# A change to a kernel

A Trainium2 kernel in raw Bass. Each change is traced through the code before it is run; then its result is given, and at the end why.

## The kernel

This version passes the check below. Parts that the changes do not touch are left out, as marked.

~~~python
from contextlib import ExitStack
import itertools
import concourse.bass as bass
from concourse import mybir
from concourse.alu_op_type import AluOpType as ALU
F32 = mybir.dt.float32
BF16 = mybir.dt.bfloat16
ACT = mybir.ActivationFunctionType
AX = mybir.AxisListType.X
P = 128
B, S, D = 4, 256, 256
T = B * S
# ... lines 13 to 24 left out
HT = NT // 2
# ... lines 26 to 56 left out
    def tick(self, name, *event, by=1):
        assert (name, *event) not in self.found, (name, event)
        sem = self.sem(name)
        self.count[sem.name] = self.count.get(sem.name, 0) + by
        self.found[(name, *event)] = self.count[sem.name]
        return sem, by
    def landed(self, name, *event):
        return self.tick(name, *event, by=16)
    def at(self, name, *event):
        return self.sem(name), self.table[(name, *event)] if self.table else 1
class Engine:
    def __init__(self, engine):
        self.engine, self.passed = engine, {}
    def wait_ge(self, sem, value):
        if self.passed.get(sem.name, 0) < value:
            self.engine.wait_ge(sem, value)
            self.passed[sem.name] = value
def row_layout():
    at, rows = 0, {}
# ... lines 76 to 92 left out
        self.psum = ctx.enter_context(nc.psum_tensor("psum", [P, 8 * 512], F32))
        self.bank = [self.psum[:, b * 512:(b + 1) * 512] for b in range(8)]
        self.free = {b: [] for b in range(8)}
        self.X = sb("X", [P, NT, D])
# ... lines 97 to 100 left out
        self.ident = sb("ident", [P, P])
# ... lines 102 to 114 left out
        self.at = 0
    def place(self, *shape, dt=F32):
        n = 1
        for d in shape:
            n *= d
        words = n if dt == F32 else (n + 1) // 2
        words += -words % 16
        v = self.arena[:, self.at:self.at + words]
        self.at += words
        assert self.at <= ARENA, self.at
        if dt != F32:
            v = v.bitcast(dt)
        v = v[:, 0:n]
        if len(shape) == 2:
            v = v.rearrange("p (a b) -> p a b", a=shape[0])
        elif len(shape) == 3:
            v = v.rearrange("p (a b c) -> p a b c", a=shape[0], b=shape[1])
        elif len(shape) == 4:
            v = v.rearrange("p (a b c d) -> p a b c d", a=shape[0], b=shape[1], c=shape[2])
        return v
    def row(self, name):
        at, n = ROWS[name]
# ... lines 137 to 139 left out
    def bank_ready(self, b):
        for event in self.free[b]:
            self.pe.wait_ge(*self.s.at(*event))
def table_act(k, which, tag, after=()):
# ... lines 144 to 150 left out
    for _ in beside:
# ... lines 152 to 154 left out
def stats_dve(k, tag, t, *written):
    for event in written:
        k.dve.wait_ge(*k.s.at(*event))
    k.nc.vector.bn_stats(k.stats[:, t, :], k.X[:, t, :]).then_inc(*k.s.tick("bn_stats", tag, t))
def deviation_dve(k, tag, h):
    nc, at, tick = k.nc, k.s.at, k.s.tick
# ... lines 161 to 187 left out
    k.free[banks[0]] = [("xT_a", tag, h)]
    k.free[banks[1]] = [("xT_v", tag, h)]
def turned_act(k, tag, h, banks):
    k.act.wait_ge(*k.s.at("xT_ps", tag, h))
    k.nc.scalar.copy(k.xT[:, 0, h * HALF:(h + 1) * HALF], k.bank[banks[0]]).then_inc(*k.s.tick("xT_a", tag, h))
# ... lines 193 to 224 left out
        k.at = 0
# ... lines 226 to 232 left out
        self.V, self.E = k.place(NI, HALF), k.place(NI, HALF)
# ... lines 234 to 254 left out
def mamba_sp(k, m):
# ... lines 256 to 262 left out
    for h in range(2):
        nc.sync.dma_start(k.X[:, 4 * h:4 * h + 4, :], k.io["x"][:, 4 * h:4 * h + 4, :]).then_inc(*landed(f"x_in{h}"))
    nc.sync.dma_start(k.cT[:, :], k.io["cT"]).then_inc(*landed("cT_in"))
def constants_act(k, m):
# ... lines 267 to 270 left out
    nc.scalar.dma_start(k.ident[:, :], k.io["ident"]).then_inc(*landed("ident_in"))
# ... lines 272 to 275 left out
    nc, tick = k.nc, k.s.tick
# ... lines 277 to 281 left out
def mamba_pool(k, m):
    nc, pool, at, tick = k.nc, k.pool, k.s.at, k.s.tick
    pool.wait_ge(*at("ident_in"))
    n = m.NBC
    nc.gpsimd.tensor_tensor(m.row, k.ident[:, 0:n], k.ident[:, n:2 * n], ALU.add).then_inc(*tick("sel", 0))
    pool.wait_ge(*at("sel", 0))
    nc.gpsimd.tensor_tensor(m.row, m.row, k.ident[:, 2 * n:3 * n], ALU.add).then_inc(*tick("sel", 1))
# ... lines 289 to 323 left out
    nc, pe, at, tick, bank = k.nc, k.pe, k.s.at, k.s.tick, k.bank
# ... lines 325 to 424 left out
    k.free[0], k.free[1] = [("dBu", m.UNITS - 1, 0), ("Bs", m.UNITS - 1)], [("Cs", m.UNITS - 1)]
    k.free[2], k.free[3] = [("scan", m.UNITS - 1, 0)], [("scan", m.UNITS - 1, 1)]
    k.free[6], k.free[7] = [("x_m", 2)], [("x_m", 3)]
def mamba_act(k, m):
    nc, act, at, tick, bank = k.nc, k.act, k.s.at, k.s.tick, k.bank
# ... lines 430 to 434 left out
    def low(h):
# ... lines 436 to 438 left out
        nc.scalar.copy(m.low[96:96 + m.RANK, :], bank[m.bank_x[h]][96:96 + m.RANK, :]).then_inc(*tick("low", h))
# ... lines 440 to 448 left out
        nc.scalar.activation(m.E, m.E, ACT.Exp, scale=-1.0).then_inc(*tick("sp_exp", h))
# ... lines 450 to 466 left out
    for s in range(m.UNITS):
        h, n = s // NSTATE, s % NSTATE
        if shared_out(s):
# ... lines 470 to 472 left out
            nc.scalar.copy(m.Bs, bank[m.bank_B]).then_inc(*tick("Bs", s))
# ... lines 474 to 476 left out
        nc.scalar.copy(m.Cs[:, s % 2, :], bank[m.bank_C]).then_inc(*tick("Cs", s))
# ... lines 478 to 484 left out
        if s == 4:
# ... lines 486 to 488 left out
            nc.scalar.activation(m.gate, k.xn[:, :, :], ACT.Silu).then_inc(*tick("gate"))
# ... lines 490 to 503 left out
    nc, dve, at, tick, bank = k.nc, k.dve, k.s.at, k.s.tick, k.bank
# ... lines 505 to 631 left out
        k.at = HIGH
        self.gu = k.place(nf, 2, DC, P)
        self.down = k.place(nf, D)
        self.H = k.place(nf, T)
        self.G = k.place(2, HALF)
# ... lines 637 to 645 left out
    nc, pe, at, tick, bank = k.nc, k.pe, k.s.at, k.s.tick, k.bank
# ... lines 647 to 650 left out
    for f, (_, w) in enumerate(FB):
# ... lines 652 to 668 left out
        for f, (_, w) in enumerate(FB):
# ... lines 670 to 672 left out
        k.free[b] = [("d_y", t)]
# ... lines 674 to 676 left out
    nc, act, at, tick = k.nc, k.act, k.s.at, k.s.tick
    if h == 0:
        table_act(k, ACT.Silu, "d")
    for f, (_, w) in enumerate(FB):
# ... lines 681 to 690 left out
def dense_dve(k, m, h, beside):
    nc, dve, at, tick = k.nc, k.dve, k.s.at, k.s.tick
    if h == 0:
        nc.vector.tensor_scalar(m.scale, k.row("down_s"), k.tg[:, 4:5], None, ALU.mult).then_inc(*tick("d_scale"))
    for f, (_, w) in enumerate(FB):
# ... lines 696 to 698 left out
        nc.vector.scalar_tensor_tensor(
            m.H[0:w, f, h * HALF:(h + 1) * HALF], k.bank[1 + n % 2 * 2][0:w, :], k.col("up_s", f)[0:w, :],
            m.G[0:w, n % 2, :], ALU.mult, ALU.mult).then_inc(*tick("d_mul", n))
# ... lines 702 to 717 left out
def dense_pool(k, m, h, beside):
    nc, pool, at, tick = k.nc, k.pool, k.s.at, k.s.tick
    for f in range(len(FB)):
        step(beside)
    for t in range(HT * h, HT * h + HT):
        pool.wait_ge(*at("d_y", t))
        nc.gpsimd.tensor_tensor(k.X[:, t, :], k.X[:, t, :], m.Y[:, t % 2, :], ALU.add).then_inc(*tick("x_d", t))
# ... lines 725 to 735 left out
        k.at = 0
        self.W = k.place(2, 3 * HD + P + D)
# ... lines 738 to 755 left out
def attention1_sp(k, m, passes):
    if passes[0] == 0:
        mamba_left(k, k.sp)
    for N in passes:
# ... lines 760 to 763 left out
        k.nc.sync.dma_start(m.W[:, N % 2, :], k.io["w1"][N % m.NH]).then_inc(*k.s.landed(f"a1_w{N % 2}", N))
# ... lines 765 to 767 left out
    nc, bank = k.nc, k.bank
# ... lines 769 to 782 left out
    k.free[b] = [("a1_R", N, q)]
# ... lines 784 to 789 left out
    k.free[7] = [("a1_Min", N)]
# ... lines 791 to 799 left out
        k.free[b] = [("a1_in", N, q)]
def a1_projected_act(k, m, N, q):
    act, at, nc = k.act, k.s.at, k.nc
# ... lines 803 to 809 left out
    nc.scalar.copy(m.R[:, N % 3, q, :, :], v).then_inc(*k.s.tick("a1_R", N, q))
# ... lines 811 to 823 left out
    nc, dve, at, tick = k.nc, k.dve, k.s.at, k.s.tick
# ... lines 825 to 904 left out
    for _ in range(4):
# ... lines 906 to 914 left out
    nc, pe, at, tick, bank = k.nc, k.pe, k.s.at, k.s.tick, k.bank
# ... lines 916 to 924 left out
        k.free[w] = [("a1_E", u)]
# ... lines 926 to 942 left out
        k.free[4] = [("a1_Z", u)]
# ... lines 944 to 952 left out
        k.free[5] = [("x_a1", u)]
# ... lines 954 to 978 left out
    nc, act, at, tick, bank = k.nc, k.act, k.s.at, k.s.tick, k.bank
# ... lines 980 to 1011 left out
def attention1_dve(k, m, beside):
    nc, dve, at, tick, bank = k.nc, k.dve, k.s.at, k.s.tick, k.bank
# ... lines 1014 to 1048 left out
    for u in range(m.UNITS):
# ... lines 1050 to 1059 left out
        elif not first and N + 3 < m.PASSES:
# ... lines 1061 to 1073 left out
def attention1_left(k, eng):
    eng.wait_ge(*k.s.at("x_a1", 63))
# ... lines 1076 to 1081 stand in the diff
        self.NS = (HALF * keep + experts * (P - 1)) // P
        self.S, self.Q = 32, HT * keep
        E, S = experts, self.S
        k.at = 29056
# ... lines 1086 to 1088 left out
        k.at = 29952
        self.W = k.place(E * 768)
        k.at = 29952
        self.Yg = [None, k.place(self.Q, D)]
        k.at = 15488
        self.Yg[0] = k.place(6, D)
        k.at = 15488
# ... lines 1096 to 1098 left out
        k.at = 15488 + 6 * D
# ... lines 1100 to 1107 left out
        self.counts = [k.place((HT + 1) * E) for _ in range(2)]
        self.slot, self.rank, self.mine = k.place(2, HT, E), k.place(2, HT, E), k.place(2, HT, E)
        self.pos, self.second = k.place(2, self.Q), k.place(2, self.Q)
        self.offs = [self.whole(k, S, mybir.dt.int32) for _ in range(2)]
# ... lines 1112 to 1118 stand in the diff
        self.H, self.HT = k.place(2, P), k.place(2, P)
        self.Ys = k.place(self.YS, D)
        assert k.at <= FIRST, k.at
        k.at = 27424
# ... lines 1123 to 1126 left out
        self.regs = [[k.nc.tensor.alloc_register(f"{tag}_w{a}{i}") for i in range(8)] for a in range(2)]
        self.at_row = {}
# ... lines 1129 to 1134 stand in the diff
        h, i = divmod(n, self.NS)
        pair = (h * ((self.NS + 1) // 2) + i // 2) % (ring // 2)
        return pair, pair * 2 + i % 2
# ... lines 1138 to 1144 left out
def sorted_first_sp(k, m):
    nc, tag, E = k.nc, m.tag, m.experts
# ... lines 1147 to 1149 left out
    nc.sync.dma_start(m.Wsh, k.io["moe1"][E]).then_inc(*k.s.landed("e_wsh", tag))
    for g in range(0, E, 4):
        nc.sync.dma_start(m.W[:, g * 768:(g + 4) * 768].rearrange("p (n w) -> p n w", n=4),
                          k.io["moe1"][g:g + 4].rearrange("n p w -> p n w")).then_inc(*k.s.landed(f"e_wall{g // 4}", tag))
def sorted_rows_sp(k, m, h, i):
    two = m.pairs(h)[i]
    k.sp.wait_ge(*k.s.at(f"e_scatter{h}", m.tag, m.Q - 1))
    ring, first = m.place(two[0], m.RING)
    before = (m.pairs(0) + m.pairs(1))[:h * len(m.pairs(0)) + i][-(m.RING // 2):]
# ... lines 1159 to 1163 left out
def sorted_results_sp(k, m, h, i):
    two = m.pairs(h)[i]
    k.sp.wait_ge(*k.s.at("e_y", m.tag, two[-1]))
    ring, first = m.place(two[0], m.YS)
    k.nc.sync.dma_start(k.results[h][i * 2 * P:(i + 1) * 2 * P, :].rearrange("(p n) d -> p n d", n=2),
                        m.Ys[:, first:first + 2, :]).then_inc(*k.s.landed(f"e_ys{ring}", m.tag, two[0]))
def sorted_sp(k, m):
    pairs, ahead = len(m.pairs(0)), m.RING // 2 + 1
# ... lines 1172 to 1180 stand in the diff
    yield
    turn_pe(k, tag, h, pair(2))
# ... lines 1183 to 1192 left out
    mm.then_inc(*tick("e_logits", tag, h))
    k.free[b] = [("e_score", tag, h)]
# ... lines 1195 to 1202 stand in the diff
    mask, upto, every = m.maskb[:, h], m.steps[:, 0:P], m.steps[:, P:2 * P]
    nc.tensor.matmul(bank[b][:, 0:HT * E], upto, mask.rearrange("p t e -> p (t e)"), start=True, stop=False)
# ... lines 1205 to 1210 left out
    k.free[b] = [("e_counts", tag, h)]
    yield
def sorted_head_act(k, m, h, pair):
    nc, act, at, tick, bank, tag, E = k.nc, k.act, k.s.at, k.s.tick, k.bank, m.tag, m.experts
    yield
    yield
    turned_act(k, tag, h, pair(2))
    yield
# ... lines 1219 to 1228 stand in the diff
    tiles = slice(HT * h, HT * h + HT)
    ext, top, rep, score, cw, tot, mask = (v[:, tiles] for v in (m.ext, m.top, m.rep, m.score, m.cw, m.tot, m.mask))
# ... lines 1231 to 1247 left out
    dve.wait_ge(*at("e_pads", tag))
    after("ext")
# ... lines 1250 to 1256 stand in the diff
    for t in range(HT):
        mr = nc.vector.match_replace(rep[:, t, :], top[:, t, :], ext[:, t, :], BIG)
# ... lines 1259 to 1278 left out
    b = m.counts[h]
    upto, total = b[:, 0:HT * E].rearrange("p (t e) -> p t e", e=E), b[:, HT * E:(HT + 1) * E]
    segs, ends = m.segs[:, h], m.ends[h]
    dve.wait_ge(*at("e_counts", tag, h))
# ... lines 1283 to 1322 left out
def sorted_head_pool(k, m, h):
    nc, pool, at, tick, tag = k.nc, k.pool, k.s.at, k.s.tick, m.tag
    deviation_pool(k, tag, h)
    if h == 0:
        nc.gpsimd.memset(m.ext[:, :, m.experts:m.experts + 8 - m.keep], -BIG).then_inc(*tick("e_pads", tag))
# ... lines 1328 to 1340 stand in the diff
        if q % 2:
            yield
def steps_of(m, beside, step_of, shared):
    for n in range(2 * m.NS + 2):
        h = min(n // m.NS, 1)
        if n == m.NS:
# ... lines 1347 to 1351 left out
def sorted_pe(k, m, beside, last):
    nc, pe, at, tick, bank, tag, NS, E = k.nc, k.pe, k.s.at, k.s.tick, k.bank, m.tag, m.NS, m.experts
    total = 2 * NS
# ... lines 1355 to 1357 left out
    def turned(n):
        b = n % 2
        ring, place = m.place(n, m.RING)
        pe.wait_ge(*at(f"e_xr{ring}", tag, n - n % NS % 2))
        k.bank_ready(b)
        for c in range(DC):
            mm = nc.tensor.transpose(bank[b][:, c * P:(c + 1) * P], m.Xr[:, place, c * P:(c + 1) * P], k.ident[:, :])
        mm.then_inc(*tick("e_xt_ps", tag, n))
# ... lines 1366 to 1372 stand in the diff
        k.bank_ready(b)
        for g in range(0, E, 4):
            pe.wait_ge(*at(f"e_wall{g // 4}", tag))
        place = nc.tensor.snap(m.regs[i // 8 % 2][i % 8], min_val=0, max_val=(E - 1) * 768)
        m.at_row[n] = place
        for c in range(DC):
            mm = nc.tensor.matmul(bank[b][:, 0:D], m.xgT[:, n % 2, c, :], m.W[:, bass.ds(place + c * D, D)],
                                  start=c == 0, stop=c == DC - 1)
        mm.then_inc(*tick("e_up", tag, n))
# ... lines 1382 to 1396 stand in the diff
        turned(0)
# ... lines 1398 to 1412 left out
def sorted_act(k, m, beside, last):
    nc, act, at, tick, bank, tag, NS = k.nc, k.act, k.s.at, k.s.tick, k.bank, m.tag, m.NS
    total = 2 * NS
    def turned(n):
        act.wait_ge(*at("e_xt_ps", tag, n))
        if n >= 2:
            act.wait_ge(*at("e_up", tag, n - 2))
        nc.scalar.copy(m.xgT[:, n % 2, :, :], bank[n % 2][:, 0:D].rearrange("p (c t) -> p c t", c=DC)).then_inc(
# ... lines 1421 to 1434 stand in the diff
            step(beside[0])
# ... lines 1436 to 1449 left out
def sorted_dve(k, m, beside, last):
    nc, dve, at, tick, bank, tag, NS = k.nc, k.dve, k.s.at, k.s.tick, k.bank, m.tag, m.NS
    total = 2 * NS
    def mul(n):
        dve.wait_ge(*at("e_up", tag, n))
# ... lines 1455 to 1461 stand in the diff
        ring, place = m.place(n, m.YS)
        h, i = divmod(n, NS)
        pairs = m.pairs(0) + m.pairs(1)
# ... lines 1465 to 1471 stand in the diff
    def step_of(n):
# ... lines 1473 to 1483 left out
        for _ in range(2):
# ... lines 1485 to 1487 left out
def shared_pe(k, m, h, pair):
    nc, pe, at, tick, bank, tag = k.nc, k.pe, k.s.at, k.s.tick, k.bank, m.tag
    xT_wait(k, pe, tag, h)
    pe.wait_ge(*at("e_wsh", tag))
    for which in range(2):
        b = pair(0)[which]
        k.bank_ready(b)
        for c in range(DC):
            mm = nc.tensor.matmul(bank[b], m.Wsh[:, c * D + which * P:c * D + (which + 1) * P],
# ... lines 1497 to 1507 stand in the diff
                              start=True, stop=True)
# ... lines 1509 to 1512 left out
def shared_act(k, m, h, pair):
    k.act.wait_ge(*k.s.at("e_gate", m.tag, "shared", h))
    if h:
        k.act.wait_ge(*k.s.at("e_mul", m.tag, "shared", 0))
    k.nc.scalar.activation(m.Gs, k.bank[pair(0)[0]], ACT.Silu).then_inc(*k.s.tick("e_silu", m.tag, "shared", h))
    yield
def shared_dve(k, m, h, pair):
    nc, dve, at, tick, bank, tag = k.nc, k.dve, k.s.at, k.s.tick, k.bank, m.tag
    yield
    dve.wait_ge(*at("e_up", tag, "shared", h))
    dve.wait_ge(*at("e_silu", tag, "shared", h))
# ... lines 1524 to 1535 stand in the diff
def combined_landing(m, h, q):
    return (m.Yg[h][:, q, :], f"e_yg1{q // 2}", q | 1) if h else (m.Yg[h][:, q % m.RING, :], f"e_yg0{q % m.RING}", q)
def combined_pool(k, m, h):
    pool, at, tag = k.pool, k.s.at, m.tag
    for two in m.pairs(h)[-(m.YS // 2):]:
# ... lines 1541 to 1553 stand in the diff
    dve.wait_ge(*at("e_kw", tag, h))
    for q in range(m.Q):
        j, t = q // m.keep, HT * h + q // m.keep
        tile, name, last = combined_landing(m, h, q)
        dve.wait_ge(*at(name, tag, h, last))
        dve.wait_ge(*(at("x_e", tag, h, q - 1) if q % m.keep else at("x_e", tag, h, "shared", j)))
        nc.vector.scalar_tensor_tensor(k.X[:, t, :], tile, m.kw[:, h, q:q + 1], k.X[:, t, :],
                                       ALU.mult, ALU.add).then_inc(*tick("x_e", tag, h, q))
        if q % m.keep == m.keep - 1:
            stats_dve(k, nxt, t, ("x_e", tag, h, q))
        if q == m.Q - 1:
            deviation_dve(k, nxt, h)
        if q % 2 or (h == 0 and q % 4 == 0):
            yield
# ... lines 1568 to 1576 left out
        k.at = LAST
        self.W = k.place(self.SLOTS, 3, 256)
        self.wr = k.place(DC, experts)
        self.H, self.G = k.place(4, HALF), k.place(4, HALF)
# ... lines 1581 to 1588 left out
def moe_first_sp(k, m, router, weights):
    k.nc.sync.dma_start(m.wr[:, :, :], router).then_inc(*k.s.landed("e_wr", m.tag))
    for st in range(m.SLOTS):
        k.nc.sync.dma_start(m.W[:, st, :, :], weights[st]).then_inc(*k.s.landed(f"e_w{st}", m.tag, st))
def moe_sp(k, m, weights, steps):
    for st in steps:
        if st >= m.SLOTS:
            k.sp.wait_ge(*k.s.at("e_out", m.tag, st - m.SLOTS, 1))
            slot = st % m.SLOTS
            k.nc.sync.dma_start(m.W[:, slot, :, :], weights[st % m.total]).then_inc(*k.s.landed(f"e_w{slot}", m.tag, st))
# ... lines 1599 to 1614 left out
    k.free[b] = [("e_score", tag, h)] if tag == "m1" else [("e_ext", tag, h)]
# ... lines 1616 to 1619 left out
    act, at, tag = k.act, k.s.at, m.tag
# ... lines 1621 to 1636 left out
    nc, dve, at, tick, tag, E = k.nc, k.dve, k.s.at, k.s.tick, m.tag, m.experts
# ... lines 1638 to 1691 left out
    for _ in range(6):
        yield
def moe_gate_up_pe(k, m, st, beside=None, points=1):
    nc, pe, at, tick, bank, tag = k.nc, k.pe, k.s.at, k.s.tick, k.bank, m.tag
# ... lines 1696 to 1699 left out
    for which in range(2):
# ... lines 1701 to 1705 left out
        mm.then_inc(*tick(("e_gate", "e_up")[which], tag, st))
        k.free[b] = [(("e_silu", "e_mul")[which], tag, st)]
        if points > 1:
            step(beside[(st - 1) // m.total])
def moe_pe(k, m, beside, points=1, begun=0, last=lambda: None, drain=True):
    nc, pe, at, tick, bank, tag = k.nc, k.pe, k.s.at, k.s.tick, k.bank, m.tag
    def down(st):
        r, slot, w = st % 4, st % m.SLOTS, st % 2
        pe.wait_ge(*at("e_mul", tag, st))
# ... lines 1715 to 1742 left out
def moe_act(k, m, beside, points=1, last=lambda: None, drain=True):
    nc, act, at, tick, bank, tag = k.nc, k.act, k.s.at, k.s.tick, k.bank, m.tag
    def silu(st):
        r, w = st % 4, st % 2
        act.wait_ge(*at("e_gate", tag, st))
        if st >= 4:
            act.wait_ge(*at("e_mul", tag, st - 4))
        nc.scalar.activation(m.G[:, r, :], bank[2 * w], ACT.Silu).then_inc(*tick("e_silu", tag, st))
# ... lines 1751 to 1768 left out
def moe_dve(k, m, nxt, beside, points=1, last=lambda: None, drain=True):
    nc, dve, at, tick, bank, tag = k.nc, k.dve, k.s.at, k.s.tick, k.bank, m.tag
    def mul(st):
        r, w = st % 4, st % 2
        dve.wait_ge(*at("e_up", tag, st))
        dve.wait_ge(*at("e_silu", tag, st))
        if st >= 4:
            dve.wait_ge(*at("e_out", tag, st - 4, 1))
        nc.vector.tensor_tensor(m.H[:, r, :], bank[2 * w + 1], m.G[:, r, :], ALU.mult).then_inc(*tick("e_mul", tag, st))
# ... lines 1778 to 1815 left out
        for _ in range(points if st + 1 < m.steps else points // 2 or 1):
# ... lines 1817 to 1833 left out
        k.at = FIRST
        self.W, self.Wo = k.place(6, D), k.place(DC, D)
# ... lines 1836 to 1839 left out
        k.at = 0
# ... lines 1841 to 1846 left out
        k.at = 29056 + 128
        self.root, self.newton = k.place(2, 4 * NH), k.place(2, 4 * NH)
        k.at = 14976
# ... lines 1850 to 1864 left out
def a2_first_sp(k, m):
    nc, landed = k.nc, k.s.landed
    nc.sync.dma_start(m.W, k.io["w2"]).then_inc(*landed("a2_w"))
# ... lines 1868 to 1872 left out
    nc, at, tick = k.nc, k.s.at, k.s.tick
# ... lines 1874 to 1881 left out
    nc, dve, at, tick, STEPS = k.nc, k.dve, k.s.at, k.s.tick, m.STEPS
# ... lines 1883 to 1892 left out
    nc, pool, at, tick, STEPS = k.nc, k.pool, k.s.at, k.s.tick, m.STEPS
# ... lines 1894 to 1901 left out
    nc, pool, at, tick, STEPS = k.nc, k.pool, k.s.at, k.s.tick, m.STEPS
# ... lines 1903 to 1910 left out
    nc, pe, at, tick, bank, STEPS = k.nc, k.pe, k.s.at, k.s.tick, k.bank, m.STEPS
# ... lines 1912 to 1926 left out
def a2_exponentials_act(k, m, s):
    nc, act, at, tick, STEPS, KM = k.nc, k.act, k.s.at, k.s.tick, m.STEPS, m.KM
# ... lines 1929 to 1934 left out
    if s >= 2:
        act.wait_ge(*at("a2_T", s - 2, 1))
# ... lines 1937 to 1941 left out
def a2_maxima_dve(k, m, s):
    nc, dve, at, tick, bank, KM = k.nc, k.dve, k.s.at, k.s.tick, k.bank, m.KM
    u = s % 2
    if s >= 2:
        dve.wait_ge(*at("a2_T", s - 2, 1))
# ... lines 1947 to 1975 left out
        k.free[n] = [("a2_QT", h, c)] if q else [("a2_KT", h, c)]
# ... lines 1977 to 1983 left out
    nc, dve, at, tick = k.nc, k.dve, k.s.at, k.s.tick
# ... lines 1985 to 1990 left out
    nc, dve, at, tick = k.nc, k.dve, k.s.at, k.s.tick
# ... lines 1992 to 2018 left out
    nc, pool, at, tick = k.nc, k.pool, k.s.at, k.s.tick
# ... lines 2020 to 2028 left out
def attention2_keys_pe(k, m, h, pair, over):
    nc, pe, at, tick, bank = k.nc, k.pe, k.s.at, k.s.tick, k.bank
    two = (2 * h, 2 * h + 1)
    if h == 0:
        pe.wait_ge(*at("a2_bias"))
        pe.wait_ge(*at("a2_ind"))
        n = pair(0)[0]
        k.bank_ready(n)
        for j in range(2):
            mm = nc.tensor.matmul(bank[n][:, j * D:(j + 1) * D], m.ind[0:2, j, :], m.bias[0:2, 0, :],
                                  start=True, stop=True)
        mm.then_inc(*tick("a2_bias_ps"))
        k.free[n] = [("a2_cen", "bK", 2)]
    yield
    yield
    pe.wait_ge(*at("a2_cen", "W", 2))
    pe.wait_ge(*at("sets", 1))
    for i, b in enumerate(two):
        first, second = k.cT[:, 2 * b * P:(2 * b + 1) * P], [k.sets[:, n, b, :] for n in range(2)]
        kb, vb = pair(2 + i)
        k.bank_ready(kb)
        nc.tensor.matmul(bank[kb][:, 0:D], first, m.W[:, 2, :], start=True, stop=True)
        nc.tensor.matmul(bank[kb][:, D:], second[0], m.W[:, 2, :], start=True, stop=False)
        nc.tensor.matmul(bank[kb][:, D:], second[1], m.W[:, 3, :], start=False, stop=True).then_inc(*tick("a2_k", b))
        k.free[kb] = [("a2_xc", 0, b)]
        k.bank_ready(vb)
        nc.tensor.matmul(bank[vb][:, 0:D], first, m.W[:, 4, :], start=True, stop=True)
        nc.tensor.matmul(bank[vb][:, D:], second[0], m.W[:, 4, :], start=True, stop=True).then_inc(*tick("a2_v", b))
        k.free[vb] = [("a2_V", b)]
        yield
    v2 = pair(4)[0]
    k.bank_ready(v2)
    for i, b in enumerate(two):
        mm = nc.tensor.matmul(bank[v2][:, i * D:(i + 1) * D], k.sets[:, 1, b, :], m.W[:, 5, :], start=True, stop=True)
    mm.then_inc(*tick("a2_v2", h))
    k.free[v2] = [("a2_V2", h)]
    for _ in range(over - 4):
        yield
    a2_over_pe(k, m, h, 0, pair(over))
    yield
def attention2_keys_act(k, m, h, pair):
    nc, act, at, tick, bank = k.nc, k.act, k.s.at, k.s.tick, k.bank
# ... lines 2071 to 2086 left out
def attention2_keys_dve(k, m, h, pair, over):
    nc, dve, at, tick, bank = k.nc, k.dve, k.s.at, k.s.tick, k.bank
    two = (2 * h, 2 * h + 1)
    yield
    if h == 0:
        attention1_left(k, dve)
        dve.wait_ge(*at("a2_bias_ps"))
        centre_dve(k, m, "bK", m.heads(m.bK.rearrange("p j n -> p (j n)")), m.heads(bank[pair(0)[0]]), 2 * m.NH)
    yield
    for i, b in enumerate(two):
        dve.wait_ge(*at("a2_k", b))
        if h:
            dve.wait_ge(*at("a2_N", 0, b - 2))
        nc.vector.tensor_tensor(m.xc[:, i].rearrange("p h d -> p (h d)"), bank[pair(2 + i)[0]],
                                m.bK.rearrange("p j n -> p (j n)"), ALU.add).then_inc(*tick("a2_xc", 0, b))
        yield
    yield
    for b in two:
        yield
        a2_variance_dve(k, m, h, 0, b)
    yield
    a2_root_dve(k, m, h, 0)
    for _ in range(over - 7):
        yield
    dve.wait_ge(*at("a2_aff"))
    for c in range(DC):
        dve.wait_ge(*at("a2_over", 0, h, c))
        dv = m.KT[:, c, h * HALF:(h + 1) * HALF].rearrange("p (b t) -> p b t", b=2)
        sv = bank[pair(over)[c]].rearrange("p (b t) -> p b t", b=2)
        for n, keys in ((2, slice(0, m.KM)), (4, slice(m.KM, S))):
            a = nc.vector.tensor_scalar(dv[:, :, keys], sv[:, :, keys], m.aff[:, n:n + 1],
                                        m.aff[:, n + 1:n + 2], ALU.mult, ALU.add)
        a.then_inc(*tick("a2_KT", h, c))
    yield
def attention2_keys_pool(k, m, h, start):
    nc, pool, at, tick = k.nc, k.pool, k.s.at, k.s.tick
# ... lines 2123 to 2130 left out
    for _ in range(start):
# ... lines 2132 to 2135 left out
def attention2_queries_pe(k, m, h, pair, over):
    nc, pe, at, tick, bank = k.nc, k.pe, k.s.at, k.s.tick, k.bank
# ... lines 2138 to 2142 left out
    xT_wait(k, pe, "a2", h)
    pe.wait_ge(*at("a2_cen", "bQ", 2))
    pe.wait_ge(*at("a2_cen", "W", 2))
# ... lines 2146 to 2154 left out
        k.free[qb] = [("a2_xc", 1, b)]
    for _ in range(over - 3):
# ... lines 2157 to 2204 left out
def attention2_queries_pool(k, m, h):
# ... lines 2206 to 2211 left out
    pool.wait_ge(*at("xn", "a2", HT * h + HT - 1))
# ... lines 2213 to 2225 left out
def attention2_pe(k, m, beside, fill):
    nc, pe, at, tick, bank = k.nc, k.pe, k.s.at, k.s.tick, k.bank
    STEPS = m.STEPS
    def transposed(s):
        u = s % 2
        pe.wait_ge(*at("a2_E", s))
        for w in range(2):
# ... lines 2233 to 2237 left out
            mm.then_inc(*tick("a2_T", s, w))
# ... lines 2239 to 2307 left out
def attention2_act(k, m, beside):
    nc, act, at, tick, bank = k.nc, k.act, k.s.at, k.s.tick, k.bank
    STEPS, KM = m.STEPS, m.KM
    for s in range(B * STEPS):
        b, g, u = s // STEPS, s % STEPS, s % 2
        act.wait_ge(*at("a2_T", s, 0))
        if s >= 2:
            act.wait_ge(*at("a2_AV", s - 2))
        nc.scalar.copy(m.PT[:, 2 * u, :, :], bank[4].rearrange("p (t d) -> p t d", t=2)).then_inc(*tick("a2_PTa", s))
# ... lines 2317 to 2320 left out
        if g == STEPS - 1:
# ... lines 2322 to 2324 left out
            nc.scalar.copy(m.OS[:, 0:2, :], bank[6].rearrange("p (q t) -> p q t", q=2)).then_inc(*tick("a2_OSa", b))
# ... lines 2326 to 2329 left out
def out_act(k, m, b):
# ... lines 2331 to 2333 left out
    k.nc.scalar.copy(m.OT, k.bank[4].rearrange("p (c t) -> p c t", c=DC)).then_inc(*k.s.tick("a2_OT", b))
def attention2_dve(k, m, beside):
# ... lines 2336 to 2358 left out
    for s in range(B * STEPS):
# ... lines 2360 to 2368 left out
        dve.wait_ge(*at("a2_T", s, 1))
# ... lines 2370 to 2502 left out
def quantised_pool(k, m, h):
    nc, pool, at, tick = k.nc, k.pool, k.s.at, k.s.tick
    deviation_pool(k, "q", h)
    if h == 0:
# ... lines 2507 to 2509 left out
        nc.gpsimd.tensor_copy(m.identb, k.ident[:, :]).then_inc(*tick("q_made"))
# ... lines 2511 to 2596 left out
def quantised_act(k, m, h, pair):
# ... lines 2598 to 2608 left out
    def turned(l, name, dst, b):
        act.wait_ge(*at("q_turn", l.n, h, name))
        nc.scalar.copy(dst, bank[b].bitcast(BF16)[:, 0:l.nd * HALF].rearrange("p (c t) -> p c t", c=l.nd)).then_inc(
# ... lines 2612 to 2619 left out
    for l in m.layers[h]:
# ... lines 2621 to 2626 left out
        nc.scalar.copy(l.sB[:, 0:2 * l.F], bank[pair(at0 + 4)[1]][:, 0:2 * l.F]).then_inc(*tick("q_sB", n, h, 0))
# ... lines 2628 to 2638 left out
        nc.scalar.copy(l.sB, bank[pair(at0 + 9)[1]]).then_inc(*tick("q_sB", n, h, 1))
        yield
        yield
        if n == 1:
            for i in range(2):
                act.wait_ge(*at("q_hid", 1, h, i))
            nc.scalar.activation(m.act[:, l.tiles, :], l.hid[:, :, 0:P], ACT.Silu).then_inc(*tick("q_silu", h))
# ... lines 2646 to 2862 left out
def chosen_act(k, m, h, pair):
# ... lines 2864 to 2873 left out
    nc.scalar.copy(v["xg"], bank[pair(0)[0]][:, 0:2 * P].rearrange("p (c n) -> p c n", c=DC)).then_inc(*tick("c_xg", h))
    act.wait_ge(*at("c_selT_ps", h))
    nc.scalar.copy(v["selT"].rearrange("p t n -> p (t n)"), bank[pair(0)[1]]).then_inc(*tick("c_selT", h))
# ... lines 2877 to 2887 left out
def chosen_dve(k, m, h, pair):
# ... lines 2889 to 2949 left out
    for j in range(HT):
# ... lines 2951 to 2953 left out
        nc.vector.scalar_tensor_tensor(k.X[:, t, :], bank[b0][:, 0:D], v["weight"][:, j:j + 1],
                                       k.X[:, t, :], ALU.mult, ALU.add).then_inc(*tick("x_c", t))
    yield
def finish_sp(k):
    for h in range(2):
        k.sp.wait_ge(*k.s.at("x_c", 4 * h + 3))
        k.nc.sync.dma_start(k.io["out"][:, 4 * h:4 * h + 4, :],
                            k.X[:, 4 * h:4 * h + 4, :]).then_inc(*k.s.landed(f"out{h}"))
    for h in range(2):
        k.sp.wait_ge(*k.s.at(f"out{h}"))
def both(*parts):
    parts = list(parts)
    while parts:
        parts = [p for p in parts if next(p, parts) is not parts]
        yield
def later(n, part):
    for _ in range(n):
        yield
    yield from part
# ... lines 2973 to 2986 left out
def beside_attention1(i):
# ... lines 2988 to 2994 stand in the diff
    return pair_of((i + 1) // 4)
def beside_chosen(i):
# ... lines 2997 to 2999 left out
def a2_begin_act(k, m):
    table_act(k, ACT.Exp, "a2")
# ... lines 3002 to 3019 left out
def tensor_program(k, st):
    m1, a2, ex, at2 = st.moe1, st.attention2, beside_experts, beside_attention2
# ... lines 3022 to 3024 left out
    attention1_pe(k, st.attention1, (head_pe(k, "a1", 1, beside_attention1(0)),
                                     later(2, sorted_head_pe(k, m1, 0, beside_attention1))))
    sorted_pe(k, m1, (both(shared_pe(k, m1, 0, ex), sorted_head_pe(k, m1, 1, ex),
# ... lines 3028 to 3034 stand in the diff
    first = later(1, quantised_pe(k, st.quantised, 0, beside_points))
    moe_pe(k, st.moe2, (moe_head_pe(k, st.moe2, 1, beside_points),
                        first), 4, begun=2, drain=False)
    rest(both(quantised_pe(k, st.quantised, 1, beside_chosen),
              then(first, 6, chosen_pe(k, st.chosen, 0, beside_quantised))))
    rest(chosen_pe(k, st.chosen, 1, beside_quantised))
def scalar_program(k, st):
    m1, a2, ex, at2 = st.moe1, st.attention2, beside_experts, beside_attention2
# ... lines 3043 to 3046 left out
    attention1_act(k, st.attention1, (
        head_act(k, "a1", 1, beside_attention1(0)),
        later(2, begun(lambda: dense_left(k, k.act), sorted_head_act(k, m1, 0, beside_attention1)))))
    sorted_act(k, m1, (both(shared_act(k, m1, 0, ex), sorted_head_act(k, m1, 1, ex),
                            later(KEYS, attention2_keys_act(k, a2, 0, ex))),
                       both(shared_act(k, m1, 1, ex), later(QUERIES, attention2_queries_act(k, a2, 0, ex, OVER)))),
               lambda: a2_begin_act(k, a2))
    attention2_act(k, a2, (
        both(later(1, attention2_keys_act(k, a2, 1, at2)), later(12, attention2_queries_act(k, a2, 1, at2, OVER))),
        later(4, begun(lambda: sorted_left(k, k.act, m1), moe_head_act(k, st.moe2, 0, at2)))))
    first = later(1, quantised_act(k, st.quantised, 0, beside_points))
    moe_act(k, st.moe2, (moe_head_act(k, st.moe2, 1, beside_points),
                         first), 4, drain=False)
    rest(both(quantised_act(k, st.quantised, 1, beside_chosen),
              then(first, 6, begun(lambda: moe_left(k, k.act, st.moe2), chosen_act(k, st.chosen, 0, beside_quantised)))))
    rest(chosen_act(k, st.chosen, 1, beside_quantised))
def vector_program(k, st):
    m1, a2, ex, at2 = st.moe1, st.attention2, beside_experts, beside_attention2
# ... lines 3065 to 3067 left out
    attention1_dve(k, st.attention1, (
        head_dve(k, "a1", 1, beside_attention1(0)),
        later(2, begun(lambda: dense_left(k, k.dve), one_by_one(sorted_head_dve(k, m1, 0, beside_attention1),
                                                               attention2_centred_dve(k, a2))))))
    sorted_dve(k, m1, (both(shared_dve(k, m1, 0, ex), sorted_head_dve(k, m1, 1, ex),
                            later(KEYS, attention2_keys_dve(k, a2, 0, ex, OVER))),
                       both(shared_dve(k, m1, 1, ex), later(COMBINED, combined_dve(k, m1, 0, "a2")),
# ... lines 3075 to 3081 stand in the diff
    moe_dve(k, st.moe2, "q", (moe_head_dve(k, st.moe2, 1, beside_points),
                              first), 4, drain=False)
    rest(both(quantised_dve(k, st.quantised, 1, beside_chosen),
              then(first, 6, begun(lambda: moe_left(k, k.dve, st.moe2), chosen_dve(k, st.chosen, 0, beside_quantised)))))
    rest(chosen_dve(k, st.chosen, 1, beside_quantised))
def gpsimd_program(k, st):
    m1, a2 = st.moe1, st.attention2
    constants_pool(k, st.mamba)
    sorted_zeros_pool(k, m1)
# ... lines 3091 to 3093 left out
    attention1_pool(k, st.attention1, (
        head_pool(k, "a1", 1),
        later(2, begun(lambda: dense_left(k, k.pool), sorted_head_pool(k, m1, 0)))))
    sorted_pool(k, m1, (one_by_one(sorted_head_pool(k, m1, 1), attention2_keys_pool(k, a2, 0, 0)),
                        one_by_one(combined_pool(k, m1, 0), attention2_queries_pool(k, a2, 0))))
    attention2_pool(k, a2, (
        both(combined_pool(k, m1, 1), later(9, attention2_keys_pool(k, a2, 1, 0)), later(12, attention2_queries_pool(k, a2, 1))),
        later(4, begun(lambda: sorted_left(k, k.pool, m1), moe_head_pool(k, st.moe2, 0)))))
    first = later(1, quantised_pool(k, st.quantised, 0))
# ... lines 3103 to 3122 left out
def layout(inputs):
# ... lines 3124 to 3168 left out
    m1 = [np.concatenate([a["L1_ffn_w_" + n], a["L1_ffn_sw_" + n][None]]) for n in ("gate", "up", "down")]
# ... lines 3170 to 3232 left out
~~~

## The check

Each version is built for the chip and then run in the instruction-level simulator with its race detector on. The run must end, and the outputs must be finite and agree with the reference within bounds. A version can fail by a data race, a semaphore race, a deadlock, NaN or inf, wrong values, a read of memory that it has not written, or a refusal by the build. The simulator fills memory that was never written with NaN and refuses most reads of bytes that still belong to an earlier tile.

## Change 1, to the kernel above

~~~diff
--- before.py
+++ after.py
@@ -1076,6 +1076,8 @@
     eng.wait_ge(*k.s.at("a1_PT", 63))
 class Sorted:
     RING, YS = 6, 4
+    GU = 2, 3, 5
+    DOWN = 12
     def __init__(self, k, tag, experts, keep, gate):
         self.tag, self.experts, self.keep = tag, experts, keep
         self.g = k.tg[:, gate:gate + 1]
@@ -1112,7 +1114,7 @@
         self.steps = k.place(2 * P, dt=BF16)
         self.consts = k.place(S + 4 + 4 + HT * E + E)
         self.Xr, self.xgT = k.place(self.RING, D), k.place(2, DC, P)
-        self.G, self.Wsh = k.place(2, P), k.place(768)
+        self.G, self.Wsh = k.place(3, P), k.place(768)
         self.Hs, self.Gs = k.place(HALF), k.place(HALF)
         assert k.at <= 23856, k.at
         k.at = 23856
@@ -1129,6 +1131,9 @@
     @staticmethod
     def whole(k, n, dt=mybir.dt.uint32):
         return k.place(n).bitcast(dt)
+    @staticmethod
+    def turned_hidden(bank, n):
+        return bank[4][:, n % 2 * P:(n % 2 + 1) * P]
     def pairs(self, h):
         return [range(h * self.NS + i, h * self.NS + min(i + 2, self.NS)) for i in range(0, self.NS, 2)]
     def place(self, n, ring):
@@ -1172,9 +1177,9 @@
     for i in range(ahead):
         sorted_rows_sp(k, m, 0, i)
     for g in range(2 * pairs):
+        sorted_results_sp(k, m, *divmod(g, pairs))
         if g + ahead < 2 * pairs:
             sorted_rows_sp(k, m, *divmod(g + ahead, pairs))
-        sorted_results_sp(k, m, *divmod(g, pairs))
 def sorted_head_pe(k, m, h, pair):
     nc, pe, at, tick, bank, tag, E = k.nc, k.pe, k.s.at, k.s.tick, k.bank, m.tag, m.experts
     yield
@@ -1195,8 +1200,7 @@
     yield
     yield
     yield
-    yield
-    b = pair(7)[1]
+    b = pair(6)[1]
     pe.wait_ge(*at("e_sort", tag, h, "maskb"))
     pe.wait_ge(*at("e_steps", tag))
     k.bank_ready(b)
@@ -1219,10 +1223,10 @@
     act.wait_ge(*at("e_logits", tag, h))
     nc.scalar.activation(m.score[:, HT * h:HT * h + HT, :], bank[pair(3)[0]][:, 0:HT * E].rearrange("p (t e) -> p t e", t=HT),
                          ACT.Tanh, scale=0.5).then_inc(*tick("e_score", tag, h))
-    for _ in range(4):
+    for _ in range(3):
         yield
     act.wait_ge(*at("e_ranks", tag, h))
-    nc.scalar.copy(m.counts[h], bank[pair(7)[1]][:, 0:(HT + 1) * E]).then_inc(*tick("e_counts", tag, h))
+    nc.scalar.copy(m.counts[h], bank[pair(6)[1]][:, 0:(HT + 1) * E]).then_inc(*tick("e_counts", tag, h))
     yield
 def sorted_head_dve(k, m, h, pair):
     nc, dve, at, tick, bank, tag, E, S = k.nc, k.dve, k.s.at, k.s.tick, k.bank, m.tag, m.experts, m.S
@@ -1250,7 +1254,6 @@
     for t in range(HT):
         mx = nc.vector.max(top[:, t, :], ext[:, t, 0:E])
     mx.then_inc(*done("top"))
-    yield
     after("top")
     nc.vector.memset(top[:, :, m.keep:8], -BIG).then_inc(*done("top_kept"))
     after("top_kept")
@@ -1328,13 +1331,15 @@
         nc.gpsimd.memset(m.steps[:, P:2 * P], 1.0)
         pool.wait_ge(*at("e_upper", tag))
         nc.gpsimd.tensor_copy(m.steps[:, 0:P], m.upper).then_inc(*tick("e_steps", tag))
-    for _ in range(10):
+    for _ in range(8):
         yield
     for t in range(HT * h, HT * h + HT):
         pool.wait_ge(*at("xn", tag, t))
     pool.wait_ge(*at("e_zeroed", tag, 1))
     pool.wait_ge(*at("e_sort", tag, h, "rowk"))
     for q in range(m.Q):
+        if h and q and q % 4 == 0:
+            pool.wait_ge(*at("e_up", tag, 7 + q))
         nc.gpsimd.indirect_dma_start(
             k.tokens[h], bass.IndirectOffsetOnAxis(ap=m.rowk[h][:, q:q + 1], axis=0),
             k.xn[:, HT * h + q // m.keep, :], None).then_inc(*k.s.landed(f"e_scatter{h}", tag, q))
@@ -1366,7 +1371,7 @@
         k.free[b] = [("e_xt", tag, n)]
     def gate_up(n):
         h, i = divmod(n, NS)
-        b = 2 + n % 2
+        b = m.GU[n % 3]
         if i % 8 == 0:
             loaded(h, i // 8)
         pe.wait_ge(*at("e_xt", tag, n))
@@ -1382,15 +1387,18 @@
         k.free[b] = [("e_mul", tag, n)]
     def hidden_turned(n):
         pe.wait_ge(*at("e_mul", tag, n))
-        k.bank_ready(4)
-        nc.tensor.transpose(bank[4][:, 0:P], m.H[:, n % 2, :], k.ident[:, :]).then_inc(*tick("e_ht_ps", tag, n))
-        k.free[4] = [("e_ht", tag, n)]
+        if n >= 2:
+            pe.wait_ge(*at("e_ht", tag, n - 2))
+        else:
+            k.bank_ready(4)
+        nc.tensor.transpose(m.turned_hidden(bank, n), m.H[:, n % 2, :], k.ident[:, :]).then_inc(*tick("e_ht_ps", tag, n))
     def down(n):
         pe.wait_ge(*at("e_ht", tag, n))
-        k.bank_ready(5)
-        nc.tensor.matmul(bank[5][:, 0:D], m.HT[:, n % 2, :], m.W[:, bass.ds(m.at_row.pop(n) + 2 * D, D)],
+        if n:
+            pe.wait_ge(*at("e_y", tag, n - 1))
+        nc.tensor.matmul(bank[4][:, D:], m.HT[:, n % 2, :], m.W[:, bass.ds(m.at_row.pop(n) + 2 * D, D)],
                          start=True, stop=True).then_inc(*tick("e_out", tag, n))
-        k.free[5] = [("e_y", tag, n)]
+        k.free[4] = [("e_y", tag, n)]
     def first():
         for _ in range(2):
             step(beside[0])
@@ -1421,14 +1429,14 @@
             *tick("e_xt", tag, n))
     def silu(n):
         act.wait_ge(*at("e_up", tag, n))
-        if n >= 2:
-            act.wait_ge(*at("e_mul", tag, n - 2))
-        nc.scalar.activation(m.G[:, n % 2, :], bank[2 + n % 2][:, 0:P], ACT.Silu).then_inc(*tick("e_silu", tag, n))
+        if n >= 3:
+            act.wait_ge(*at("e_mul", tag, n - 3))
+        nc.scalar.activation(m.G[:, n % 3, :], bank[m.GU[n % 3]][:, 0:P], ACT.Silu).then_inc(*tick("e_silu", tag, n))
     def hidden_turned(n):
         act.wait_ge(*at("e_ht_ps", tag, n))
         if n >= 2:
             act.wait_ge(*at("e_out", tag, n - 2))
-        nc.scalar.copy(m.HT[:, n % 2, :], bank[4][:, 0:P]).then_inc(*tick("e_ht", tag, n))
+        nc.scalar.copy(m.HT[:, n % 2, :], m.turned_hidden(bank, n)).then_inc(*tick("e_ht", tag, n))
     def first():
         table_act(k, ACT.Silu, tag)
         for _ in range(2):
@@ -1455,7 +1463,7 @@
         dve.wait_ge(*at("e_silu", tag, n))
         if n >= 2:
             dve.wait_ge(*at("e_ht_ps", tag, n - 2))
-        nc.vector.tensor_tensor(m.H[:, n % 2, :], bank[2 + n % 2][:, P:D], m.G[:, n % 2, :], ALU.mult).then_inc(
+        nc.vector.tensor_tensor(m.H[:, n % 2, :], bank[m.GU[n % 3]][:, P:D], m.G[:, n % 3, :], ALU.mult).then_inc(
             *tick("e_mul", tag, n))
     def result(n):
         dve.wait_ge(*at("e_out", tag, n))
@@ -1465,7 +1473,7 @@
         before = h * len(m.pairs(0)) + i // 2 - m.YS // 2
         if before >= 0:
             dve.wait_ge(*at(f"e_ys{ring}", tag, pairs[before][0]))
-        nc.vector.tensor_copy(m.Ys[:, place, :], bank[5][:, 0:D]).then_inc(*tick("e_y", tag, n))
+        nc.vector.tensor_copy(m.Ys[:, place, :], bank[4][:, D:]).then_inc(*tick("e_y", tag, n))
     def first():
         for _ in range(2):
             step(beside[0])
@@ -1497,11 +1505,11 @@
                                   k.xT[:, c, h * HALF:(h + 1) * HALF], start=c == 0, stop=c == DC - 1)
         mm.then_inc(*tick(("e_gate", "e_up")[which], tag, "shared", h))
         k.free[b] = [(("e_silu", "e_mul")[which], tag, "shared", h)]
-    for _ in range(4):
+    for _ in range(m.DOWN):
         yield
     pe.wait_ge(*at("e_mul", tag, "shared", h))
     for j in range(HT):
-        b = pair(4)[j // 2]
+        b = pair(m.DOWN)[j // 2]
         if j % 2 == 0:
             k.bank_ready(b)
         mm = nc.tensor.matmul(bank[b][:, j % 2 * D:(j % 2 + 1) * D], m.Hs[:, j * P:(j + 1) * P], m.Wsh[:, 2 * D:],
@@ -1524,12 +1532,12 @@
     if h:
         dve.wait_ge(*at("e_out", tag, "shared", 0, 1))
     nc.vector.tensor_tensor(m.Hs, bank[pair(0)[1]], m.Gs, ALU.mult).then_inc(*tick("e_mul", tag, "shared", h))
-    for _ in range(3):
+    for _ in range(m.DOWN - 1):
         yield
     for j in range(HT):
         t = HT * h + j
         dve.wait_ge(*at("e_out", tag, "shared", h, j // 2))
-        nc.vector.scalar_tensor_tensor(k.X[:, t, :], bank[pair(4)[j // 2]][:, j % 2 * D:(j % 2 + 1) * D], m.g, k.X[:, t, :],
+        nc.vector.scalar_tensor_tensor(k.X[:, t, :], bank[pair(m.DOWN)[j // 2]][:, j % 2 * D:(j % 2 + 1) * D], m.g, k.X[:, t, :],
                                        ALU.mult, ALU.add).then_inc(*tick("x_e", tag, h, "shared", j))
         if j % 2:
             yield
@@ -1541,13 +1549,17 @@
         pool.wait_ge(*at(f"e_ys{m.place(two[0], m.YS)[0]}", tag, two[0]))
     pool.wait_ge(*at("e_kw", tag, 1))
     for q in range(m.Q):
+        if h and q and q % 3 == 0:
+            pool.wait_ge(*at("a2_T", q // 3 - 1, 1))
+        elif not h and q and q % 4 == 0:
+            pool.wait_ge(*at("e_up", tag, m.NS + 5 + 3 * q // 4))
         if not h and q >= m.RING:
             pool.wait_ge(*at("x_e", tag, h, q - m.RING))
         tile, name, _ = combined_landing(m, h, q)
         k.nc.gpsimd.indirect_dma_start(
             tile, None, k.results[h],
             bass.IndirectOffsetOnAxis(ap=m.rowk[h][:, q:q + 1], axis=0)).then_inc(*k.s.landed(name, tag, h, q))
-        if q % 2:
+        if q % 3 if h else q % 2:
             yield
 def combined_dve(k, m, h, nxt):
     nc, dve, at, tick, tag = k.nc, k.dve, k.s.at, k.s.tick, m.tag
@@ -2988,7 +3000,7 @@
     return 6, 7
 def beside_experts(i):
     return 6, 7
-KEYS, COMBINED, QUERIES, OVER = 13, 5, 17, 9
+KEYS, COMBINED, QUERIES, OVER, KEYS_OVER = 18, 7, 19, 9, 12
 def beside_attention2(i):
     return 4, 5
 def beside_points(i):
@@ -3028,7 +3040,7 @@
                            later(KEYS, attention2_keys_pe(k, a2, 0, ex, OVER))),
                       both(shared_pe(k, m1, 1, ex), later(QUERIES, attention2_queries_pe(k, a2, 0, ex, OVER)))),
               lambda: a2_scores_pe(k, a2, 0))
-    attention2_pe(k, a2, (both(later(1, attention2_keys_pe(k, a2, 1, at2, OVER)),
+    attention2_pe(k, a2, (both(later(1, attention2_keys_pe(k, a2, 1, at2, KEYS_OVER)),
                                later(12, attention2_queries_pe(k, a2, 1, at2, OVER))),
                           later(4, moe_head_pe(k, st.moe2, 0, at2))),
                   [lambda: moe_gate_up_pe(k, st.moe2, 0), lambda: moe_gate_up_pe(k, st.moe2, 1)])
@@ -3075,7 +3087,7 @@
                             later(QUERIES, attention2_queries_dve(k, a2, 0, ex, OVER)))),
                lambda: a2_maxima_dve(k, a2, 0))
     attention2_dve(k, a2, (
-        both(later(3, combined_dve(k, m1, 1, "a2")), later(1, attention2_keys_dve(k, a2, 1, at2, OVER)),
+        both(later(5, combined_dve(k, m1, 1, "a2")), later(1, attention2_keys_dve(k, a2, 1, at2, KEYS_OVER)),
              later(12, attention2_queries_dve(k, a2, 1, at2, OVER))),
         later(4, begun(lambda: sorted_left(k, k.dve, m1), moe_head_dve(k, st.moe2, 0, at2)))))
     first = later(1, quantised_dve(k, st.quantised, 0, beside_points))
~~~

### Trace

1. The hunks in order.
- `Sorted`: adds `GU = 2, 3, 5` and `DOWN = 12`; `G` goes from two to three `P`-wide slots.
- `turned_hidden`: names one of two 128-column halves of bank 4's columns 0:256.
- `sorted_sp`: the store of results `g` moves before the load of rows `g + ahead`.
- Head on PE, ACT, DVE and Pool: the counts matmul goes from `pair(7)` to `pair(6)`, a yield is removed on PE, ACT and DVE, and Pool waits 8 yields instead of 10.
- Scatter: Pool waits on `e_up` `7 + q` when `h`, `q` and `q % 4 == 0`.
- `gate_up`, `silu`, `mul`: banks and `G` rotate by `n % 3`.
- `hidden_turned`, `down`, `result`: transposes use bank 4 columns 0:256, the down product bank 4 columns 256:512.
- `shared_*`: the down part moves from yield 4 to `m.DOWN`.
- `combined_pool`: new waits on `a2_T` and `e_up`, and another yield pattern.
- Beat constants change; `KEYS_OVER = 12` goes to both PE and DVE.

2. Space. `G` grows by 128 words under `assert k.at <= 23856, k.at`. The region starts at `15488 + 6 * D` = 17024, but lines 1100 to 1107 place more into it and are left out, as are `experts` and `keep`. The total cannot be formed. 128 words is 512 bytes per partition, so a refusal is possible but not shown.

3. Gate/up rotation. Trip 0 uses bank 2, trip 1 bank 3, trip 2 bank 5, trip 3 bank 2 again. `k.bank_ready(b)` then waits for `k.free[2] = [("e_mul", tag, 0)]`. That multiply runs after `e_silu` 0, so both readers have finished. The first use of bank 5 waits for whatever attention left in `k.free[5]`, `("x_a1", u)`. `silu(3)` overwrites slot 0 of `G` after `e_mul` 0, its only reader. `mul` reads `m.GU[n % 3]` and `m.G[:, n % 3, :]`, the same indices as the writer. `H` stays two deep, guarded by `e_ht_ps` `n - 2`. This closes for every trip.

4. Bank 4 by bytes. Transposes 0 and 2 write columns 0:128, transpose 1 writes 128:256. Transpose 2 waits for `e_ht` 0, which read the same half. Down 0 writes 256:512 behind transpose 0 on PE, and transpose 0 took `bank_ready(4)`. Down 1 waits for `e_y` 0, the read of the same columns. ACT reads through `turned_hidden` with the same `n`. At n = 1 `bank_ready(4)` sees either the old list or `e_y` 0; `e_y` 0 needs only down 0, already issued in that case. The last `k.free[4]` is `e_y` of the last row block, which follows its `e_ht` through `e_out`, so the next phase finds the bank fully read. Zero region: a start clears the written-bits of the bank, not its data, and each down product is one matmul with `start=True, stop=True`. No partial sum is lost, as the Trainium skill's PSUM page describes the bits.

5. Bank 4 as a bank. Can PE write one part while ACT or DVE reads another? Transpose n waits for `e_mul` n and `e_ht` n - 2, with no direct wait for `e_ht` n - 1 or `e_y` n - 1. The Trainium skill (PSUM) says two engines in one bank and quadrant at once raise an error even at disjoint columns. The printed waits therefore allow transpose n to meet the copy of n - 1 if the loop interleaves them. The order inside `step_of` is left out. The check reports a conflict only if its detector works by bank. The kernel hints at readers left apart only by events: `k.free[0]` ends with `("dBu", m.UNITS - 1, 0), ("Bs", m.UNITS - 1)`, two separate reader events for one bank, one of them an ACT copy. That is weak, since waits on lines 470 to 472 are unseen. This stays open as the main risk.

6. SP order. With `RING` 6, `ahead` is 4. Results of pair 0 now wait for `e_y` 1 before rows of pair 4 load. Reaching `e_y` 1 takes PE a few blocks further, and pairs 0 to 3 (blocks 0 to 7) are already loaded. A middle trip g has pairs up to g + 3 loaded while `e_y` 2g + 1 is awaited, the same lead of six blocks. At the last trips no rows remain. The wait for half 1's scatters now sits behind a result rather than ahead of it. No cycle appears.

7. Pool scatter waits. For `h` = 1, q = 4 waits for `e_up` 11, q = 8 for 15. The keys part on Pool comes after, under `one_by_one`, and the other engines start keys at beat 18, with variance six or more beats later. PE reaches the `e_up` events with no printed dependence on those scatters, as half 1 rows come only after `NS` blocks. Each `e_up` increment comes from PE, which completes matmuls in program order, so the count is unambiguous. Closed on the printed lines.

8. Gather waits. For h = 0, q = 4 waits for `e_up` NS + 8, q = 8 for NS + 11. `combined_dve` starts at beat 7 and yields three times per four q, so q = 4 is near beat 10; the gather is released earlier. PE needs `e_mul` only three blocks back, which DVE has issued. For h = 1, q = 3 waits for `a2_T` 0 and q = 6 for `a2_T` 1, while DVE starts at beat 5 and consumes two q per beat. DVE does not wait ahead of these releases. Closed, subject to the left-out beat loops.

9. Head and shared beats. Counts: PE uses `pair(6)[1]` and ACT the same after three yields from beat 3. Shared down: PE yields 12 times after beat 0; DVE does its multiply at beat 1, then 11 yields, so both sit at beat 12. Keys start at 18, queries at 19, and the head used pairs 2, 3 and 6 earlier. No other user of banks 6 and 7 in those beats is printed. `X` updates for shared and combined are all on DVE, the combined ones with `x_e` waits.

10. Keys over in attention 2. PE reaches the over part at beat 1 + 12 = 13; DVE writes `a2_KT` at beat 14. Queries start at 12. Could PE wait there on a bank that only a later DVE beat frees? `range(over - 3)` follows the query matmuls and no yield stands between `k.free[qb]` and that loop, which suggests those matmuls sit at segment 3, beat 15. In `both`, keys run before queries on DVE, so `a2_KT` is issued before any beat 14 query work. The query's first lines and the beat loops of attention 2 are left out, so this stays open.

11. Weighing. Byte ordering of every renamed buffer closes. The riskiest new access is the transpose into part of bank 4 beside reads of its other columns; `pe.wait_ge(*at("e_ht", tag, n - 2))` and `pe.wait_ge(*at("e_y", tag, n - 1))` close it by bytes but not by bank. A bank conflict ranks first among possible faults, then a stall from beat shifts, then space. None is certain, so the forecast is a pass with a bank conflict as the main doubt.

Verdict before the run: it passes the check (chance of passing: 64 in 100).

### Result

The version failed with a data race.

~~~text
PsumBankConflict: PSUM bank conflict (core 0): PE WRITE(psum) and the earlier Activation READ(psum) both use PSUM bank 4, partitions 0-31, and nothing orders them: the earlier instruction is Activation instruction #569 and engine PE is only synchronized with Activation instructions through #567.
Prior Instruction I-7310 : ACT TensorCopy wait:S[s_router_ps]>=7 out=[dt.float32@arena_set+24112:[[42240, 128], [1, 128]]] in=[dt.float32@psum_set+2048:[[4096, 128], [1, 128]]]  update:S[s_scalar_steps]++1
Current Instruction I-2770 :  PE Matmult wait:S[s_mul]>=15 out=[dt.float32@psum_set+2176:[[4096, 128], [1, 128]]] in=[dt.float32@ident_set:[[128, 128], [1, 128]], dt.float32@arena_set+23984:[[42240, 128], [1, 128]]] start_tensor_calc=True stop_tensor_calc=True is_transpose=True tile_size=(128, 128) tile_position=(0, 0)  update:S[s_router_ps]++1
~~~

## Why change 1 failed

Another version passed the same check. Against the failing version (the hunks that bear on the fault; 4 others are left out):

~~~diff
--- before.py
+++ after.py
@@ -1131,9 +1130,6 @@
     @staticmethod
     def whole(k, n, dt=mybir.dt.uint32):
         return k.place(n).bitcast(dt)
-    @staticmethod
-    def turned_hidden(bank, n):
-        return bank[4][:, n % 2 * P:(n % 2 + 1) * P]
     def pairs(self, h):
         return [range(h * self.NS + i, h * self.NS + min(i + 2, self.NS)) for i in range(0, self.NS, 2)]
     def place(self, n, ring):
@@ -1371,7 +1367,7 @@
         k.free[b] = [("e_xt", tag, n)]
     def gate_up(n):
         h, i = divmod(n, NS)
-        b = m.GU[n % 3]
+        b = 2 + n % 2
         if i % 8 == 0:
             loaded(h, i // 8)
         pe.wait_ge(*at("e_xt", tag, n))
@@ -1387,18 +1383,15 @@
         k.free[b] = [("e_mul", tag, n)]
     def hidden_turned(n):
         pe.wait_ge(*at("e_mul", tag, n))
-        if n >= 2:
-            pe.wait_ge(*at("e_ht", tag, n - 2))
-        else:
-            k.bank_ready(4)
-        nc.tensor.transpose(m.turned_hidden(bank, n), m.H[:, n % 2, :], k.ident[:, :]).then_inc(*tick("e_ht_ps", tag, n))
+        k.bank_ready(4)
+        nc.tensor.transpose(bank[4][:, 0:P], m.H[:, n % 2, :], k.ident[:, :]).then_inc(*tick("e_ht_ps", tag, n))
+        k.free[4] = [("e_ht", tag, n)]
     def down(n):
         pe.wait_ge(*at("e_ht", tag, n))
-        if n:
-            pe.wait_ge(*at("e_y", tag, n - 1))
-        nc.tensor.matmul(bank[4][:, D:], m.HT[:, n % 2, :], m.W[:, bass.ds(m.at_row.pop(n) + 2 * D, D)],
+        k.bank_ready(5)
+        nc.tensor.matmul(bank[5][:, 0:D], m.HT[:, n % 2, :], m.W[:, bass.ds(m.at_row.pop(n) + 2 * D, D)],
                          start=True, stop=True).then_inc(*tick("e_out", tag, n))
-        k.free[4] = [("e_y", tag, n)]
+        k.free[5] = [("e_y", tag, n)]
     def first():
         for _ in range(2):
             step(beside[0])
@@ -1429,14 +1422,14 @@
             *tick("e_xt", tag, n))
     def silu(n):
         act.wait_ge(*at("e_up", tag, n))
-        if n >= 3:
-            act.wait_ge(*at("e_mul", tag, n - 3))
-        nc.scalar.activation(m.G[:, n % 3, :], bank[m.GU[n % 3]][:, 0:P], ACT.Silu).then_inc(*tick("e_silu", tag, n))
+        if n >= 2:
+            act.wait_ge(*at("e_mul", tag, n - 2))
+        nc.scalar.activation(m.G[:, n % 2, :], bank[2 + n % 2][:, 0:P], ACT.Silu).then_inc(*tick("e_silu", tag, n))
     def hidden_turned(n):
         act.wait_ge(*at("e_ht_ps", tag, n))
         if n >= 2:
             act.wait_ge(*at("e_out", tag, n - 2))
-        nc.scalar.copy(m.HT[:, n % 2, :], m.turned_hidden(bank, n)).then_inc(*tick("e_ht", tag, n))
+        nc.scalar.copy(m.HT[:, n % 2, :], bank[4][:, 0:P]).then_inc(*tick("e_ht", tag, n))
     def first():
         table_act(k, ACT.Silu, tag)
         for _ in range(2):
@@ -1473,7 +1466,7 @@
         before = h * len(m.pairs(0)) + i // 2 - m.YS // 2
         if before >= 0:
             dve.wait_ge(*at(f"e_ys{ring}", tag, pairs[before][0]))
-        nc.vector.tensor_copy(m.Ys[:, place, :], bank[4][:, D:]).then_inc(*tick("e_y", tag, n))
+        nc.vector.tensor_copy(m.Ys[:, place, :], bank[5][:, 0:D]).then_inc(*tick("e_y", tag, n))
     def first():
         for _ in range(2):
             step(beside[0])
~~~

The failing version lets PE write bank 4 while ACT reads it. The write at `psum_set+2176` is column 128 of bank 4, with input `arena_set+23984`, slot 1 of `H`: an odd transpose. The ACT read at `psum_set+2048`, writing `arena_set+24112`, is the copy of the other half into slot 0 of `HT`: likely block n - 1.

For n >= 2, `hidden_turned` waits for `e_mul` n and `e_ht` n - 2. For n = 1 `bank_ready(4)` adds nothing about `e_ht` 0 unless `down(0)` has already been issued. Nothing in it names `e_ht` n - 1. PE is synchronised with ACT only through #567; the copy is #569. Which n is meant is not printed.

The deciding rule is bank, not bytes. The message applies it, and the Trainium skill's PSUM page says a TensorE write against another engine collides per bank and quadrant even at disjoint columns.

The repair sets `k.free[4] = [("e_ht", tag, n)]` and calls `k.bank_ready(4)` before every transpose, so transpose n waits for copy n - 1. The down product returns to bank 5. This is a real ordering, hence a cure. By that page a run on the chip would go wrong if the two overlap: error status 1004 and likely wrong reads; not run.

The trace in hindsight. Step 5 had the fault and let it go. It stated that transpose n lacks a wait for `e_ht` n - 1, cited the rule about disjoint columns, then assumed the detector might work by bytes. The check fails a version for a data race, and the run reports this PSUM bank conflict as one. The hint from `("dBu", m.UNITS - 1, 0), ("Bs", m.UNITS - 1)` shows only that a bank's next writer waits for both readers; it says nothing of how the detector works.

Step 4 was sound by bytes, but its case at n = 1 where `bank_ready(4)` sees the old list is exactly a transpose with no wait for copy 0. Step 11 ranked the conflict first and still forecast a pass. The removed `k.free[4] = [("e_ht", tag, n)]` was the printed protection.

Step 6 called pairs 0 to 3 "already loaded"; they are only issued, and `RING` 6 holds three pairs. The `e_y` reader that step 5 also named sharing bank 4 is gone in the passing version.

To carry over. When a change packs two rotating PSUM buffers into one bank, check that each PE write waits for every other engine's read of that bank and quadrant, including reads of other columns, and not only for the last reader of the same half.
